# A change to a kernel

A Trainium2 kernel in raw Bass. Each change is traced through the code before it is run; then its result is given, and at the end why.

## The inputs

From the reference program:

~~~python
kernel_name = 'mk_conv_preact_d2_conv_nchw512_r2_f55387'
~~~

The reference program's inputs, by name, type and shape:

~~~text
x: float32 [16, 256, 32, 32]
L0_conv_conv_w: float32 [64, 256, 1, 1]
L0_conv_conv_b: float32 [64]
L0_conv_conv_k_w: float32 [1, 2, 1, 1]
L0_conv_conv_k_b: float32 [1]
L0_conv_conv_k2_w: float32 [1, 2, 1, 1]
L0_conv_conv_k2_b: float32 [1]
L0_conv_conv_kernel_w: float32 [25, 1, 1, 1]
L0_conv_conv_kernel_b: float32 [25]
L0_conv_conv_kernel2_w: float32 [9, 1, 1, 1]
L0_conv_conv_kernel2_b: float32 [9]
L0_conv_adap_bias: float32 [64]
L0_conv_atrous_bias: float32 [64]
L0_conv_fuse_w: float32 [256, 128, 1, 1]
L0_conv_fuse_b: float32 [256]
L1_conv_Wq: float32 [256, 256]
L1_conv_Wkv: float32 [512, 256]
L1_conv_Wout_w: float32 [256, 256]
L1_conv_Wout_b: float32 [256]
L1_conv_rel_h: float32 [31, 16]
L1_conv_rel_w: float32 [31, 16]
~~~

## The kernel

This version passes the check below. Parts that the changes do not touch are left out, as marked.

~~~python
from contextlib import ExitStack
import numpy as np
import concourse.bass as bass
from concourse import mybir
F32 = mybir.dt.float32
BF16 = mybir.dt.bfloat16
ALU = mybir.AluOpType
ACT = mybir.ActivationFunctionType
AX = mybir.AxisListType
N, C, H, W = 16, 256, 32, 32
HW = H * W
HALF = HW // 2
NC2 = C // 128
CM = 64
GROUP = 8
EPS = 1e-5
BATCH = 4
BATCHES = N // BATCH
LO, HI = slice(0, 64), slice(64, 128)
PITCH = 17
QUADS = 9
PLANE = QUADS * PITCH
SPLIT = 8
FCH = SPLIT * PLANE
IMG = CM * FCH
SET = 16 * PLANE
GROUPS = 16
KROWS = 128
LEAD = 4
RUN = GROUPS * PLANE
COPY = RUN + LEAD
WCOL = 2 * 4 * 2 * 2
WIDE = WCOL * 4
WALL = GROUPS * WIDE
PALL = GROUPS * WCOL
WIN = 16
KEYS = WIN * WIN
IN0, IN1 = 8, 24
MORE, LESS = ((0, 0), (0, 1), (2, 1), (3, 1)), ((0, 0), (2, 1), (3, 1))
ACT_UNITS = [MORE, LESS, LESS, MORE]
XS_BEFORE = [0, 8, 14, 20, 28]
CHAINS = [(0, 4), (4, 8), (8, 12), (12, 14), (14, 16)]
WHOLE = 8
COLS = {}
_at = 0
for _name, _n in (("gmat", 128), ("fw", 256), ("sel", KROWS), ("mask16", GROUPS), ("wk", WCOL), ("bk", WCOL),
                  ("on", WCOL), ("mask4", 4), ("mix", 6), ("cb", 1), ("yb", 1), ("fb", NC2), ("wb", NC2)):
    COLS[_name] = slice(_at, _at + _n)
    _at += _n
COLUMNS = _at
def build(nc, x, cw_t, columns, wkv, wout_t, out):
    with ExitStack() as ctx:
        def sb(name, shape, dt=F32):
            return ctx.enter_context(nc.sbuf_tensor(name, shape, dt))
        def pb(name, cols):
            return ctx.enter_context(nc.psum_tensor(name, [128, cols], F32))
        def sem(name):
            return ctx.enter_context(nc.semaphore(name))
        fd = nc.dram_tensor("fd", [N * IMG], F32)
        xs = sb("xs", [128, N * NC2 * HW])
        fc = [sb(f"fc{b}", [128, COPY]) for b in range(2)]
        reg = sb("reg", [128, 3072 + WALL + 96])
        yt = reg[:, 0:1024]
        y2 = [reg[:, 1024:2048], reg[:, 2048:3072]]
        wa = sb("wa", [128, WALL])
        wbuf = [wa[:, :], reg[:, 3072:3072 + WALL]]
        own = sb("own", [128, 5 * FCH])
        slots = [reg[:, q * FCH:(q + 1) * FCH] for q in range(3)] + \
                [own[:, q * FCH:(q + 1) * FCH] for q in range(5)]
        junkt = sb("junkt", [128, 1024])
        wsc = [junkt[:, 512 * b:512 * (b + 1)].rearrange("p (c j m) -> p c j m", c=NC2, j=BATCH) for b in range(2)]
        junk = [junkt[:, 512 * b:512 * (b + 1)].bitcast(BF16) for b in range(2)]
        junkl = [wa[:, 512 * b:512 * (b + 1)].bitcast(BF16) for b in range(2)]
        pre = [sb(f"pre{b}", [128, PALL]) for b in range(2)]
        sv = sb("sv", [128, N * GROUPS * 2])
        at = sb("at", [128, NC2 * C])
        cst = sb("cst", [128, COLUMNS])
        cwt = sb("cw", [128, NC2 * 128])
        cw = cwt[:, :].rearrange("p (c m) -> p c m", c=NC2)
        gmat, fw, fb, wb, cb = (cst[:, COLS[k]] for k in ("gmat", "fw", "fb", "wb", "cb"))
        yb, mixv = cst[:, COLS["yb"]], cst[:, COLS["mix"]]
        sel, mask16 = cst[0:64, COLS["sel"]], cst[0:64, COLS["mask16"]]
        wkc, bkc, onc, mask4 = (cst[0:KROWS, COLS[k]] for k in ("wk", "bk", "on", "mask4"))
        wv, wot = reg[:, 3672:4184], reg[:, 4184:4696]
        sx = reg[0:64, 4696:5208].rearrange("p (n g v) -> p n g v", n=N, v=2)
        sm = sb("sm", [128, 624])
        cut = [0]
        def small(n):
            cut[0] += n
            return sm[:, cut[0] - n:cut[0]]
        mv = small(2 * NC2 * N).rearrange("p (n c s) -> p n c s", n=N, c=NC2)
        gm = small(NC2 * N).rearrange("p (c n) -> p c n", c=NC2)
# ... lines 93 to 100 left out
        s12 = small(32).rearrange("p (v n) -> p v n", v=2)
        dk = small(WCOL)[0:KROWS]
        nwb, nwk, nwk4 = small(NC2), small(NC2), small(NC2)
        minus_half = small(NC2 * BATCH)
# ... lines 105 to 108 left out
        vec = small(4 * NC2 * N).rearrange("p (n c w) -> p n c w", n=N, c=NC2)
        bs = sb("bs", [128, 8 * NC2 * 9])
        l1 = cwt[:, :]
        mean4, l1v, e2, l1r = (l1[:, 8 * k:8 * k + 8] for k in range(4))
        w1 = l1[:, 32:80].rearrange("p (m a b) -> p m a b", a=2, b=3)
        cen = l1[:, 80:112].rearrange("p (m w) -> p m w", w=4)
        gnw = [l1[:, 112 + 32 * b:144 + 32 * b].rearrange("p (c j w) -> p c j w", c=NC2, j=BATCH) for b in range(2)]
        pt0, pt12 = pb("pt0", HALF), pb("pt12", HW)
        pt = [pt0[:, :], pt12[:, 0:HALF], pt12[:, HALF:HW]]
        pf = [pb(f"pf{c}", HW) for c in range(NC2)]
# ... lines 119 to 123 left out
        s_fw = [sem(f"f_written{n}") for n in range(N)]
        s_cp = [sem(f"copies_landed{b}") for b in range(2)]
# ... lines 126 to 135 left out
        s_atm, s_at = sem("attention_product_done"), sem("attention_matrix_ready")
        s_gmm, s_fb = sem("g_product_done"), sem("fusion_bias_ready")
        s_sx, s_smm, s_sv = sem("masked_scales_ready"), sem("scales_spread"), sem("scales_ready")
        s_p0, s_w0 = sem("first_taps_computed"), sem("first_taps_ready")
        s_pre, s_w = sem("taps_computed"), sem("taps_ready")
        s_tap, s_t1, s_y2 = sem("half_tapped"), sem("half_transposed"), sem("y_ready")
        s_fuse, s_add = sem("channels_fused"), sem("x1_ready")
        s_sq, s_bs = sem("squares_ready"), sem("block_sums_ready")
# ... lines 144 to 147 left out
        def plane(n, c):
            return xs[:, (n * NC2 + c) * HW:(n * NC2 + c + 1) * HW]
        def image(ap):
            return ap.rearrange("p (r c) -> p r c", c=W)
        def inner_part(engine, n, c):
            img = image(plane(n, c))
            for b in range(2):
                rows = img[:, IN0 + 8 * b:IN0 + 8 * b + 8, IN0:IN1].rearrange("p r (b c) -> p r b c", b=2)
                add = vec[:, n, c, 2 * b:2 * b + 2].unsqueeze(1).unsqueeze(3)
                ins = engine.tensor_tensor(rows, rows, add.to_broadcast([128, 8, 2, 8]), ALU.add)
            return ins
        def wgroup(n, g, r):
            return wbuf[n % 2][0:KROWS, g * WIDE + r * 64:g * WIDE + (r + 1) * 64]
        def wchannel(n, c4):
            cols = wbuf[n % 2][0:KROWS, :].rearrange("p (k t o c) -> p k t o c", t=2, o=16, c=2)
            return cols[:, :, c4 // 2, :, c4 % 2]
        def taps_of(n):
            return pre[n % 2][0:KROWS, :].rearrange("p (k o) -> p k o", o=16)
        x_v = x.rearrange("n (c p) h w -> p (n c) (h w)", p=128)
        out_v = out.rearrange("n (c p) h w -> p (n c) (h w)", p=128)
        block = ctx.enter_context(nc.Block())
        @block.sync
        def _(sp):
            for n in range(N):
                sp.dma_start(xs[:, n * NC2 * HW:(n + 1) * NC2 * HW].rearrange("p (c f) -> p c f", c=NC2),
                             x_v[:, n * NC2:(n + 1) * NC2, :]).then_inc(s_x[n], 16)
            sp.dma_start(wv.rearrange("p (k c) -> p k c", k=2),
                         wkv[C:2 * C, :].rearrange("(k p) c -> p k c", p=128)).then_inc(s_attw, 16)
            sp.dma_start(wot.rearrange("p (k o) -> p k o", k=2),
                         wout_t.rearrange("(k p) o -> p k o", p=128)).then_inc(s_attw, 16)
            def write_f(n):
                sp.wait_ge(s_fev, n // 2 + 1)
                m = 64 * (n % 2)
                sp.dma_start(bass.AP(fd, n * IMG, [[PLANE, CM], [CM * PLANE, SPLIT], [1, PLANE]]),
                             slots[n // 2][m:m + CM, :].rearrange("p (h f) -> p h f", h=SPLIT)).then_inc(s_fw[n], 16)
            def copies(n):
                sp.wait_ge(s_fw[n], 16)
                if n >= 2:
                    sp.wait_ge(s_tap, 2 * (n - 2) + 2)
                for k in range(3):
                    sp.dma_start(fc[n % 2][k:k + 125:4, LEAD - k:LEAD - k + RUN],
                                 bass.AP(fd, n * IMG, [[SET, 32], [1, RUN]])).then_inc(s_cp[n % 2], 16)
            def store_rows(n, r0, r1):
                src = xs[:, n * NC2 * HW:(n + 1) * NC2 * HW].rearrange("p (c f) -> p c f", c=NC2)
                sp.dma_start(out_v[:, n * NC2:(n + 1) * NC2, r0 * W:r1 * W],
                             src[:, :, r0 * W:r1 * W]).then_inc(s_store, 16)
            def outer(n):
                sp.wait_ge(s_add, 2 * n + 2 + (n == N - 1))
                store_rows(n, 0, IN0)
                store_rows(n, IN1, H)
            def whole(n):
                sp.wait_ge(s_inner, n + 1)
                store_rows(n, 0, H)
            def inner_rows(n):
                sp.wait_ge(s_inner, n + 1)
                store_rows(n, IN0, IN1)
            for n in range(4):
                write_f(n)
            sp.wait_ge(s_fcz, 2)
            copies(0)
            copies(1)
# ... lines 209 to 226 left out
            inner_rows(13)
            sp.wait_ge(s_innerd, 2)
            store_rows(15, IN0, IN1)
            sp.wait_ge(s_inner, 15)
            sp.wait_ge(s_innera, 1)
            store_rows(14, IN0, IN1)
            sp.wait_ge(s_store, 16 * (8 + 3 * 8))
        @block.gpsimd
        def _(pool):
            steps = [0]
            def link(ins):
                steps[0] += 1
                ins.then_inc(s_pool, 1)
                pool.wait_ge(s_pool, steps[0])
            pool.memset(minus_half, -0.5)
            link(pool.memset(epsc, EPS))
            pool.memset(reg[:, 0:3 * FCH], 0.0).then_inc(s_zero, 1)
            pool.memset(own[:, :], 0.0).then_inc(s_zero, 1)
            def power(k):
                pool.wait_ge(s_var, k + 1)
                pool.tensor_tensor(rstds[k % 2], vareps, minus_half, ALU.pow).then_inc(s_rstd, 1)
            def scaled_weights(k):
                pool.wait_ge(s_rstd, k + 1)
                if k == BATCHES - 1:
                    pool.wait_ge(s_gm, BATCHES)
                if k == 0:
                    pool.wait_ge(s_cw, 16)
                if k >= 2:
                    pool.wait_ge(s_fmm, 2 * (k - 1))
                r = rstds[k % 2].rearrange("p (j c) -> p j c", c=NC2)
                pool.tensor_tensor(wsc[k % 2], cw[:, :, 0:CM].unsqueeze(2).to_broadcast([128, NC2, BATCH, CM]),
                                   r.rearrange("p j c -> p c j").unsqueeze(3).to_broadcast([128, NC2, BATCH, CM]),
                                   ALU.mult).then_inc(s_wsc, 1)
            for k in range(BATCHES):
                power(k)
                scaled_weights(k)
                if k < 2:
                    pool.memset(fc[k][:, :], 0.0).then_inc(s_fcz, 1)
            pool.wait_ge(s_w0, 2)
            def taps(n):
                if n == 1:
                    pool.wait_ge(s_sv, 1)
                if n == 2:
                    pool.wait_ge(s_sv, 2)
                    pool.wait_ge(s_w0, 2)
                if n >= 3:
                    pool.wait_ge(s_w, n - 2)
                dst = pre[n % 2][0:KROWS, :].rearrange("p (g k v) -> p g k v", g=GROUPS, v=2)
                scale = sv[0:KROWS, n * 32:(n + 1) * 32].rearrange("p (g v) -> p g v", v=2)
                link(pool.tensor_tensor(dst, wkc.rearrange("p (k v) -> p k v", v=2).unsqueeze(1).to_broadcast(
                    [KROWS, GROUPS, 16, 2]), scale.unsqueeze(2).to_broadcast([KROWS, GROUPS, 16, 2]), ALU.mult))
                flat = pre[n % 2][0:KROWS, :].rearrange("p (g k) -> p g k", g=GROUPS)
                pool.tensor_tensor(flat, flat, dk.unsqueeze(1).to_broadcast([KROWS, GROUPS, WCOL]),
                                   ALU.add).then_inc(s_pre, 1)
            def channel_sums(k):
                i0, i1 = CHAINS[k]
                cols = slice(NC2 * i0, NC2 * i1)
                pool.wait_ge(s_add, 2 * i1)
                pool.tensor_tensor(accq[:, 0, cols].rearrange("p (n c) -> p n c", c=NC2),
                                   raw[:, cols].rearrange("p (n c) -> p n c", c=NC2),
                                   nwk.unsqueeze(1).to_broadcast([128, i1 - i0, NC2]), ALU.add).then_inc(s_acc, 1)
# ... lines 288 to 301 left out
            def window_means(k):
# ... lines 303 to 312 left out
                pool.tensor_tensor(gnw[k % 2].rearrange("p c j w -> p j c w")[:, js],
                                   cen[:, 0:m].rearrange("p (j c) w -> p j c w", c=NC2),
                                   l1r[:, 0:m].rearrange("p (j c) -> p j c", c=NC2).unsqueeze(3).to_broadcast(
                                       [128, i1 - i0, NC2, 4]), ALU.mult).then_inc(s_gnw, 1)
            def inner(n):
                for k, (i0, i1) in enumerate(CHAINS):
                    if n == i0:
                        pool.wait_ge(s_vev, k + 1)
                inner_part(pool, n, 0)
                inner_part(pool, n, 1).then_inc(s_inner, 1)
# ... lines 323 to 343 left out
        def _(act):
            act.dma_start(cst[:, :], columns).then_inc(s_const, 16)
            act.dma_start(cw, cw_t.rearrange("(c p) m -> p c m", p=128)).then_inc(s_cw, 16)
            def x_sums(k, u):
                j, c = ACT_UNITS[k][u]
                n = k * BATCH + j
                act.wait_ge(s_x[n], 16)
                if k >= 2 and u == 0:
                    act.wait_ge(s_gout, k - 1)
                for e, (func, scale, dst) in enumerate(((ACT.Copy, 1.0 / HW, mv[:, n, c, 0:1]),
                                                        (ACT.Square, HW ** -0.5, gin[k % 2][:, j, c, 1:2]))):
                    m = XS_BEFORE[k] + 2 * u + e
                    if m >= 2:
                        act.wait_ge(s_xs, m - 1)
                    act.activation(junkl[m % 2], plane(n, c), func, scale=scale, accum_out=dst).then_inc(s_xs, 1)
            def store_f(q):
                k, p = q // 2, q % 2
                act.wait_ge(s_fmm, q + 1)
                act.wait_ge(s_fbias, 2 * (k + 1))
                if q == 0:
                    act.wait_ge(s_zero, 2)
                bias = fbias[:, 2 * (k % 2) + p:2 * (k % 2) + p + 1]
                src = fbank[q][:, :].rearrange("p (a b u s) -> p b s a u", b=4, u=16, s=2)
                dst = slots[q].rearrange("p (h s k w) -> p h s k w", h=4, s=2, w=PITCH)
                for col in range(2):
                    act.activation(dst[:, 2:4, col, 0:8, 1:17], src[:, 0:2, col], ACT.Relu, bias=bias)
                    ins = act.activation(dst[:, 0:2, col, 1:9, 1:17], src[:, 2:4, col], ACT.Relu, bias=bias)
                ins.then_inc(s_fev, 1)
            def taps(n):
                act.wait_ge(s_pre, n)
                if n == 1:
                    act.wait_ge(s_fw[4], 16)
                    act.wait_ge(s_fw[5], 16)
                    act.wait_ge(s_smm, 2)
                if n >= 2:
                    act.wait_ge(s_tap, 2 * (n - 2) + 2)
                for c4 in range(4):
                    ins = act.activation(wchannel(n, c4), taps_of(n), ACT.Relu, scale=mask4[:, c4:c4 + 1])
                ins.then_inc(s_w, 1)
            def inner_vectors(k):
                i0, i1 = CHAINS[k]
                act.wait_ge(s_vec, k + 1)
                src = px[:, 64:96].rearrange("p (c j w) -> p c j w", c=NC2, j=BATCH)[:, :, 0:i1 - i0]
                act.activation(vec[:, i0:i1].rearrange("p n c w -> p c n w"), src, ACT.Copy).then_inc(s_vev, 1)
            def squares(n):
                for c in range(NC2):
                    m = NC2 * n + c
# ... lines 391 to 393 left out
                    if m == NC2 * N - 1:
                        inner_vectors(3)
                        for h, total in enumerate((accq[:, 1, m:m + 1], acch[:, 1:2])):
                            act.wait_ge(s_add, m + 1 + h)
                            cols = slice(h * HALF, (h + 1) * HALF)
                            act.activation(junk[m % 2][:, cols], plane(n, c)[:, cols], ACT.Square, bias=nwb[:, c:c + 1],
                                           accum_out=total).then_inc(s_sq, 1)
                        return
                    act.activation(junk[m % 2], plane(n, c), ACT.Square, bias=nwb[:, c:c + 1],
                                   accum_out=accq[:, 1, m:m + 1]).then_inc(s_sq, 1)
            def group_stats(k):
                m = NC2 * (CHAINS[k][1] - CHAINS[k][0])
                act.wait_ge(s_l1g, k + 1)
                if k:
                    act.wait_ge(s_gnw, k)
                act.activation(mean4[:, 0:m], px[:, 0:m], ACT.Copy, scale=KEYS / HW)
                act.activation(l1v[:, 0:m], px[:, 0:m], ACT.Square, scale=1.0 / HW)
                act.activation(e2[:, 0:m], px[:, 8:8 + m], ACT.Identity, scale=1.0 / HW,
                               bias=epsc).then_inc(s_l1e, 1)
            for u in range(4):
# ... lines 414 to 419 left out
            x_sums(2, 1)
            x_sums(2, 2)
            for u in range(4):
                x_sums(3, u)
            for q in range(2, 5):
                store_f(q)
            act.wait_ge(s_atm, 1)
            act.activation(at[:, :], pf[0][:, 0:HALF], ACT.Copy, scale=1.0 / KEYS).then_inc(s_at, 1)
            act.wait_ge(s_p0, 1)
            for c4 in (3,):
                ins = act.activation(wchannel(0, c4), taps_of(0), ACT.Relu, scale=mask4[:, c4:c4 + 1])
            ins.then_inc(s_w0, 1)
            store_f(5)
            store_f(6)
            taps(1)
            store_f(7)
            for n in range(1, N):
                if n + 1 < N:
                    taps(n + 1)
                for k, when in ((0, 5), (1, 9), (2, 13), (3, 15)):
                    if n == when:
# ... lines 441 to 453 left out
        def _(dve):
            steps = [0]
            def link(ins):
                steps[0] += 1
                ins.then_inc(s_dve, 1)
                dve.wait_ge(s_dve, steps[0])
            def x_stats(k, units):
                for j, c in units:
                    n = k * BATCH + j
                    dve.wait_ge(s_x[n], 16)
                    for h in range(2):
                        ins = dve.bn_stats(bst[:, j, c, h, :], plane(n, c)[:, h * HALF:(h + 1) * HALF])
                link(ins)
                for j, c in units:
                    ins = dve.bn_aggr(mv[:, k * BATCH + j, c, :], bst[:, j, c, :, :].rearrange("p h s -> p (h s)"))
                link(ins)
            def group_sums(k):
                m = mv[:, k * BATCH:(k + 1) * BATCH, :, :]
                g = gin[k % 2]
                parts = ((slice(1, 4), 0), (slice(1, 2) if ACT_UNITS[k] is MORE else slice(0, 2), 1))
                for js, c in parts:
                    ins = dve.tensor_tensor(g[:, js, c, 1], m[:, js, c, 0], m[:, js, c, 0], ALU.mult)
                link(ins)
                for js, c in parts:
                    ins = dve.tensor_tensor(g[:, js, c, 1], g[:, js, c, 1], m[:, js, c, 1], ALU.add)
                link(ins)
                dve.wait_ge(s_xs, XS_BEFORE[k + 1])
                dve.tensor_copy(g[:, :, :, 0], m[:, :, :, 0]).then_inc(s_gin, 1)
            def variance(k):
                dve.wait_ge(s_gout, k + 1)
                v = vareps.rearrange("p (j c) -> p j c", c=NC2)
                link(dve.tensor_copy(gflat, px[:, 0:16]))
                link(dve.tensor_tensor(v, gout[:, :, :, 0], gout[:, :, :, 0], ALU.mult))
                link(dve.tensor_tensor(v, gout[:, :, :, 1], v, ALU.subtract))
                dve.tensor_scalar(vareps, vareps, EPS, None, ALU.add).then_inc(s_var, 1)
            def scale(k):
                dve.wait_ge(s_rstd, k + 1)
                r = rstds[k % 2].rearrange("p (j c) -> p j c", c=NC2)
                dve.tensor_tensor(gmr.rearrange("p c j -> p j c"), gout[:, :, :, 0], r, ALU.mult).then_inc(s_gmr, 1)
                g = gm[:, :, k * BATCH:(k + 1) * BATCH]
                m = mv[:, k * BATCH:(k + 1) * BATCH, :, 0].rearrange("p j c -> p c j")
                link(dve.tensor_tensor(g, m, r.rearrange("p j c -> p c j"), ALU.mult))
                dve.wait_ge(s_gmr, k + 1)
                dve.tensor_tensor(g, g, gmr, ALU.subtract).then_inc(s_gm, 1)
            def f_bias(k):
                dve.wait_ge(s_pbias, k + 1)
                if k >= 2:
                    dve.wait_ge(s_fev, 2 * (k - 1))
                f = fbias[:, 2 * (k % 2):2 * (k % 2) + 2]
                for parts, first in ((LO, 0), (HI, 1)):
                    dve.tensor_scalar(f[parts, :], pt0[parts, first:4:2], -1.0, cb[parts, :],
                                      ALU.mult, ALU.add).then_inc(s_fbias, 1)
            def constants():
                dve.wait_ge(s_const, 16)
# ... lines 508 to 524 left out
            for k in range(BATCHES):
# ... lines 526 to 528 left out
                if k >= 1:
                    scale(k - 1)
                x_stats(k, ((1, 1),))
                if k >= 1:
# ... lines 533 to 535 left out
            variance(3)
            scale(3)
            dve.wait_ge(s_gmm, 1)
            link(dve.tensor_scalar(gall, px[:, 64:64 + N], cb, 0.0, ALU.add, ALU.max))
            link(dve.reduce_sum(gsum, gall, AX.X))
            link(dve.tensor_scalar(kdom, kmean, gsum, None, ALU.mult))
            for v in range(2):
                ins = dve.tensor_scalar(s12[:, v, :], gall, mixv[:, 3 * v:3 * v + 1], kdom[:, v:v + 1], ALU.mult, ALU.add)
            link(ins)
            def masked(n0, n1):
                dve.tensor_tensor(sx[:, n0:n1], mask16.unsqueeze(1).unsqueeze(3).to_broadcast([64, n1 - n0, GROUPS, 2]),
                                  s12[0:64, :, n0:n1].rearrange("p v n -> p n v").unsqueeze(2).to_broadcast(
                                      [64, n1 - n0, GROUPS, 2]), ALU.mult).then_inc(s_sx, 1)
            masked(0, 2)
            masked(2, N)
            dve.wait_ge(s_smm, 1)
            dve.tensor_copy(sv[0:KROWS, 0:64], px[0:KROWS, 0:64]).then_inc(s_sv, 1)
            dve.wait_ge(s_sv, 1)
            dst = pre[0][0:KROWS, :].rearrange("p (g k v) -> p g k v", g=GROUPS, v=2)
            scale0 = sv[0:KROWS, 0:32].rearrange("p (g v) -> p g v", v=2)
            link(dve.tensor_tensor(dst, wkc.rearrange("p (k v) -> p k v", v=2).unsqueeze(1).to_broadcast(
                [KROWS, GROUPS, 16, 2]), scale0.unsqueeze(2).to_broadcast([KROWS, GROUPS, 16, 2]), ALU.mult))
            flat = pre[0][0:KROWS, :].rearrange("p (g k) -> p g k", g=GROUPS)
            dve.tensor_tensor(flat, flat, dk.unsqueeze(1).to_broadcast([KROWS, GROUPS, WCOL]), ALU.add).then_inc(s_p0, 1)
            dve.wait_ge(s_p0, 1)
            for c4 in (0, 1, 2):
                ins = dve.tensor_scalar(wchannel(0, c4), taps_of(0), mask4[:, c4:c4 + 1], 0.0, ALU.mult, ALU.max)
            ins.then_inc(s_w0, 1)
            dve.wait_ge(s_smm, 2)
            dve.tensor_copy(sv[0:KROWS, 64:512], pf[0][0:KROWS, HALF + 64:HW]).then_inc(s_sv, 1)
            f_bias(3)
            dve.tensor_tensor(fb, pt[0][:, 96:96 + NC2], fb, ALU.add).then_inc(s_fb, 1)
            dve.wait_ge(s_fb, 1)
            def transpose_half(n, h):
                i = 2 * n + h
                dve.wait_ge(s_tap, i + 1)
                if n == 0:
                    dve.wait_ge(s_fw[0], 16)
                    dve.wait_ge(s_fw[1], 16)
                else:
                    dve.wait_ge(s_y2, n)
                dve.transpose(yt[:, h * HALF:(h + 1) * HALF], pt[i % 3]).then_inc(s_t1, 1)
            def order_image(n):
                dve.wait_ge(s_t1, 2 * n + 2)
                if n < 2:
                    for q in range(2, 6):
                        dve.wait_ge(s_fw[q], 16)
                else:
                    dve.wait_ge(s_fuse, 2 * (n - 2) + 2)
                src = yt.rearrange("p (s k q m) -> p k q s m", s=8, k=4, m=4)
                dst = y2[n % 2].rearrange("p (k a r u s) -> p k r s a u", k=4, a=2, r=4, s=2)
                for k in range(4):
                    ins = dve.transpose(dst[:, k], src[:, k])
                ins.then_inc(s_y2, 1)
            def add(n, c):
                m = NC2 * n + c
                dve.wait_ge(s_fuse, m + 1)
                dve.scalar_tensor_tensor(out=plane(n, c), in0=pf[c][:, :], scalar=fb[:, c:c + 1], in1=plane(n, c),
                                         op0=ALU.add, op1=ALU.add, accum_out=raw[:, m:m + 1]).then_inc(s_add, 1)
            def block_sums(n, c):
                m = NC2 * n + c
                dve.wait_ge(s_add, m + 1)
                src = image(plane(n, c))[:, 4:28, 4:28].rearrange("p (a r) (b c) -> p a b r c", a=3, b=3)
                if n >= 8:
                    dve.wait_ge(s_gnw, 1 if n < 12 else 2)
                dve.reduce_sum(bs[:, 9 * (m % 16):9 * (m % 16) + 9].rearrange("p (a b) -> p a b", a=3), src, AX.XY).then_inc(s_bs, 1)
            for n in range(N):
# ... lines 603 to 641 left out
            dve.tensor_tensor(gnw[0].rearrange("p c j w -> p j c w")[:, 0:2], c3,
                              l1r[:, 0:4].rearrange("p (j c) -> p j c", c=NC2).unsqueeze(3).to_broadcast(
                                  [128, 2, NC2, 4]), ALU.mult).then_inc(s_gnw, 1)
            dve.wait_ge(s_vev, 5)
            inner_part(dve, 15, 0).then_inc(s_innerd, 1)
            inner_part(dve, 15, 1).then_inc(s_innerd, 1)
        @block.tensor
        def _(pe):
            pe.wait_ge(s_const, 16)
            pe.wait_ge(s_cw, 16)
            def groups(k):
                pe.wait_ge(s_gin, k + 1)
                pe.matmul(px[:, 0:16], gmat, gin[k % 2].rearrange("p j c s -> p (j c s)"),
                          start=True, stop=True).then_inc(s_gout, 1)
            def shifts(k):
                pe.wait_ge(s_gmr, k + 1)
                for c in range(NC2):
                    mm = pe.matmul(pt0[:, 0:4], cw[:, c, :], gmr[:, c, :], start=(c == 0), stop=(c == NC2 - 1))
                mm.then_inc(s_pbias, 1)
            def f_pair(q, halves=(0, 1)):
                k, p = q // 2, q % 2
                pe.wait_ge(s_wsc, k + 1)
                if q == 7:
                    pe.wait_ge(s_at, 1)
                    pe.wait_ge(s_sv, 2)
                elif q >= 3:
                    pe.wait_ge(s_fev, q - 2 if q < 6 else q - 1)
                for h in halves:
                    for c in range(NC2):
                        for m, parts in enumerate((LO, HI)):
                            mm = pe.matmul(fbank[q][parts, h * HALF:(h + 1) * HALF], wsc[k % 2][:, c, 2 * p + m, :],
                                           plane(2 * q + m, c)[:, h * HALF:(h + 1) * HALF],
                                           start=(c == 0), stop=(c == NC2 - 1))
                if halves[-1]:
                    mm.then_inc(s_fmm, 1)
            groups(0)
            shifts(0)
# ... lines 679 to 693 left out
            for c in range(NC2):
                for e in range(NC2):
                    mm = pe.matmul(pf[0][:, C * c:C * (c + 1)], wv[:, C * e + 128 * c:C * e + 128 * (c + 1)],
                                   wot[:, C * e:C * (e + 1)], start=(e == 0), stop=(e == NC2 - 1))
            mm.then_inc(s_atm, 1)
            pe.wait_ge(s_gm, BATCHES)
            for c in range(NC2):
                mm = pe.matmul(px[:, 64:64 + N], cw[:, c, :], gm[:, c, :], start=(c == 0), stop=(c == NC2 - 1))
            mm.then_inc(s_gmm, 1)
            shifts(3)
            for c in range(NC2):
                pe.matmul(pt0[:, 96 + c:97 + c], fw[:, 128 * c:128 * (c + 1)], yb, start=True, stop=True)
            pe.wait_ge(s_sx, 1)
            flat = reg[0:64, 4696:5208]
            pe.matmul(px[0:KROWS, 0:64], sel, flat[:, 0:64], start=True, stop=True).then_inc(s_smm, 1)
            f_pair(5, (1,))
            pe.wait_ge(s_sx, 2)
            pe.matmul(pf[0][0:KROWS, HALF + 64:HW], sel, flat[:, 64:512], start=True, stop=True).then_inc(s_smm, 1)
            f_pair(6)
            f_pair(7)
            def taps(n, h):
                i = 2 * n + h
                if h == 0:
                    pe.wait_ge(s_cp[n % 2], 48 * (n // 2 + 1))
                    if n == 0:
                        pe.wait_ge(s_w0, 2)
                        pe.wait_ge(s_fb, 1)
                    else:
                        pe.wait_ge(s_w, n)
                if i == 1:
                    pe.wait_ge(s_fev, 6)
                if i >= 3:
                    pe.wait_ge(s_t1, i - 2)
                for s in range(4):
                    for r in range(2):
                        for j in range(2):
                            g = 8 * h + 2 * s + j
                            o = LEAD + g * PLANE + r * PITCH
                            rhs = fc[n % 2][0:KROWS, o:o + 8 * PITCH].rearrange("p (k w) -> p k w", w=PITCH)[:, :, 0:16]
                            mm = pe.matmul(pt[i % 3][64 * j:64 * j + 64, 128 * s:128 * s + 128], wgroup(n, g, r), rhs,
                                           start=(r == 0), stop=(r == 1), tile_position=(0, 64 * j))
                mm.then_inc(s_tap, 1)
            def fuse(n, c):
                if c == 0:
                    pe.wait_ge(s_y2, n + 1)
                if n == 0:
                    pe.wait_ge(s_fev, 2 * BATCHES - c)
                else:
                    pe.wait_ge(s_add, 2 * n - 1 + c)
                for h in range(2):
                    mm = pe.matmul(pf[c][:, h * HALF:(h + 1) * HALF], fw[:, 128 * c:128 * (c + 1)],
                                   y2[n % 2][:, h * HALF:(h + 1) * HALF], start=True, stop=True)
                    if h == 0 and (n, c) == (N - 1, 1):
                        mm.then_inc(s_fuse, 1)
                mm.then_inc(s_fuse, 1)
            def group_product(k):
                i0, i1 = CHAINS[k]
                pe.wait_ge(s_acc, k + 1)
                pe.wait_ge(s_sq, 2 * i1 + (i1 == N))
                if k:
                    pe.wait_ge(s_vev, k)
                m = NC2 * (i1 - i0)
                dst = px[:, 0:16].rearrange("p (e m) -> p e m", e=2)
                mm = pe.matmul(dst[:, :, 0:m], gmat, accq[:, :, NC2 * i0:NC2 * i1], start=True, stop=i1 < N)
                if i1 == N:
                    mm = pe.matmul(dst[:, :, m - 1:m], gmat, acch.unsqueeze(2), start=False, stop=True)
                mm.then_inc(s_l1g, 1)
            def attention(k):
                pe.wait_ge(s_gnw, k + 1)
                size = 4 * (CHAINS[k][1] - CHAINS[k][0])
                for o in range(NC2):
                    for c in range(NC2):
                        src = gnw[k % 2].rearrange("p c j w -> p c (j w)")[:, c, 0:size]
                        mm = pe.matmul(px[:, 64 + 16 * o:64 + 16 * o + size], at[:, C * c + 128 * o:C * c + 128 * (o + 1)],
                                       src, start=(c == 0), stop=(c == NC2 - 1))
                mm.then_inc(s_vec, 1)
            for n in range(N):
                taps(n, 0)
                taps(n, 1)
                for k, when in ((0, 5), (1, 9), (2, 13), (3, 15)):
                    if n == when:
                        group_product(k)
                    if n == when + 1:
                        attention(k)
                if n >= 1:
                    fuse(n - 1, 0)
                    fuse(n - 1, 1)
            fuse(N - 1, 0)
            fuse(N - 1, 1)
            attention(3)
            group_product(4)
            attention(4)
def kernel(**inputs):
    import concourse.bacc as bacc
    from concourse.bass_utils import run_bass_kernel_spmd as run
    a = {k: np.ascontiguousarray(v) for k, v in inputs.items()}
    w1, w2 = a["L0_conv_conv_kernel_w"].reshape(5, 5), a["L0_conv_conv_kernel2_w"].reshape(3, 3)
    b1, b2 = a["L0_conv_conv_kernel_b"].reshape(5, 5), a["L0_conv_conv_kernel2_b"].reshape(3, 3)
    wk, bk, on = (np.zeros((128, 2, 4, 2, 2), np.float32) for _ in range(3))
    mask4 = np.zeros((128, 4), np.float32)
    for c4 in range(4):
        for ph in range(4):
            for e in range(6):
                p = 4 * (8 * ph + 4 * (e % 2) + c4) + e // 2
                mask4[p, c4] = 1.0
                for r in range(2):
                    for rho in range(4):
                        for sig in range(2):
                            dy, dx = ph + 4 * r - rho, e - sig
                            if 0 <= dy <= 4 and 0 <= dx <= 4:
                                o = (p, r, rho, sig)
                                wk[o][0], bk[o][0], on[o][0] = w1[dy, dx], b1[dy, dx], 1.0
                                if dy % 2 == 0 and dx % 2 == 0:
                                    wk[o][1], bk[o][1], on[o][1] = w2[dy // 2, dx // 2], b2[dy // 2, dx // 2], 1.0
    row = np.arange(128)
    sel = np.zeros((128, KROWS), np.float32)
    mask16 = np.zeros((128, GROUPS), np.float32)
    for q in range(CM):
        mask16[q, q % GROUPS] = 1.0
        for k in range(3):
            sel[q, 4 * (q // GROUPS) + k:KROWS:16] = 1.0
    perm = 4 * (np.arange(CM) % GROUPS) + np.arange(CM) // GROUPS
    group_mean = (row[:, None] // GROUP == row[None, :] // GROUP).astype(np.float32) / GROUP
    j, t, s, v, c = row // 64, row // 32 % 2, row // 4 % 8, row // 2 % 2, row % 2
    order = v * CM + 4 * (2 * s + j) + 2 * t + c
    fw_t = a["L0_conv_fuse_w"].reshape(C, 2 * CM).T[order]
    y_bias = np.concatenate([a["L0_conv_adap_bias"], a["L0_conv_atrous_bias"]])[order].reshape(128, 1)
    mix = np.concatenate([a["L0_conv_conv_k_w"].reshape(-1), a["L0_conv_conv_k_b"],
                          a["L0_conv_conv_k2_w"].reshape(-1), a["L0_conv_conv_k2_b"]])
    conv_b = a["L0_conv_conv_b"][perm].reshape(CM, 1)
    cw_t = a["L0_conv_conv_w"].reshape(CM, C)[perm].T
    parts = {"gmat": group_mean, "fw": fw_t, "sel": sel, "mask16": mask16, "wk": wk.reshape(128, -1),
             "bk": bk.reshape(128, -1), "on": on.reshape(128, -1), "mask4": mask4, "mix": np.tile(mix, (128, 1)),
             "cb": np.concatenate([conv_b, conv_b], 0), "yb": y_bias,
             "fb": a["L0_conv_fuse_b"].reshape(NC2, 128).T, "wb": a["L1_conv_Wout_b"].reshape(NC2, 128).T}
    arrays = {
        "x": a["x"],
        "cw_t": np.concatenate([cw_t, cw_t], 1),
        "columns": np.concatenate([parts[k] for k in COLS], 1),
        "wkv": a["L1_conv_Wkv"],
        "wout_t": a["L1_conv_Wout_w"].T,
    }
    arrays = {k + "_dram": np.ascontiguousarray(v) for k, v in arrays.items()}
    nc = bacc.Bacc("TRN2", target_bir_lowering=False, num_devices=1, dynamic_dma_scratch_size=2048)
    args = [nc.dram_tensor(k, v.shape, mybir.dt.from_np(v.dtype), kind="ExternalInput").ap()
            for k, v in arrays.items()]
    out = nc.dram_tensor("out_dram", (N, C, H, W), F32, kind="ExternalOutput").ap()
    build(nc, *args, out)
    return run(nc, [arrays], core_ids=[0]).results[0]["out_dram"]
~~~

## The check

Each version is built for the chip and then run in the instruction-level simulator with its race detector on. The run must end, and the outputs must be finite and agree with the reference within bounds. A version can fail by a data race, a semaphore race, a deadlock, NaN or inf, wrong values, a read of memory that it has not written, or a refusal by the build. The simulator fills memory that was never written with NaN and refuses most reads of bytes that still belong to an earlier tile.

## Change 1, to the kernel above

~~~diff
--- before.py
+++ after.py
@@ -30,7 +30,7 @@
 RUN = GROUPS * PLANE
 COPY = RUN + LEAD
 WCOL = 2 * 4 * 2 * 2
-WIDE = WCOL * 4
+WIDE = WCOL * 2
 WALL = GROUPS * WIDE
 PALL = GROUPS * WCOL
 WIN = 16
@@ -44,7 +44,7 @@
 COLS = {}
 _at = 0
 for _name, _n in (("gmat", 128), ("fw", 256), ("sel", KROWS), ("mask16", GROUPS), ("wk", WCOL), ("bk", WCOL),
-                  ("on", WCOL), ("mask4", 4), ("mix", 6), ("cb", 1), ("yb", 1), ("fb", NC2), ("wb", NC2)):
+                  ("on", WCOL), ("mask2", 2), ("mix", 6), ("cb", 1), ("yb", 1), ("fb", NC2), ("wb", NC2)):
     COLS[_name] = slice(_at, _at + _n)
     _at += _n
 COLUMNS = _at
@@ -59,7 +59,7 @@
         fd = nc.dram_tensor("fd", [N * IMG], F32)
         xs = sb("xs", [128, N * NC2 * HW])
         fc = [sb(f"fc{b}", [128, COPY]) for b in range(2)]
-        reg = sb("reg", [128, 3072 + WALL + 96])
+        reg = sb("reg", [128, 5216])
         yt = reg[:, 0:1024]
         y2 = [reg[:, 1024:2048], reg[:, 2048:3072]]
         wa = sb("wa", [128, WALL])
@@ -80,7 +80,7 @@
         gmat, fw, fb, wb, cb = (cst[:, COLS[k]] for k in ("gmat", "fw", "fb", "wb", "cb"))
         yb, mixv = cst[:, COLS["yb"]], cst[:, COLS["mix"]]
         sel, mask16 = cst[0:64, COLS["sel"]], cst[0:64, COLS["mask16"]]
-        wkc, bkc, onc, mask4 = (cst[0:KROWS, COLS[k]] for k in ("wk", "bk", "on", "mask4"))
+        wkc, bkc, onc, mask2 = (cst[0:KROWS, COLS[k]] for k in ("wk", "bk", "on", "mask2"))
         wv, wot = reg[:, 3672:4184], reg[:, 4184:4696]
         sx = reg[0:64, 4696:5208].rearrange("p (n g v) -> p n g v", n=N, v=2)
         sm = sb("sm", [128, 624])
@@ -156,11 +156,10 @@
                 add = vec[:, n, c, 2 * b:2 * b + 2].unsqueeze(1).unsqueeze(3)
                 ins = engine.tensor_tensor(rows, rows, add.to_broadcast([128, 8, 2, 8]), ALU.add)
             return ins
-        def wgroup(n, g, r):
-            return wbuf[n % 2][0:KROWS, g * WIDE + r * 64:g * WIDE + (r + 1) * 64]
-        def wchannel(n, c4):
-            cols = wbuf[n % 2][0:KROWS, :].rearrange("p (k t o c) -> p k t o c", t=2, o=16, c=2)
-            return cols[:, :, c4 // 2, :, c4 % 2]
+        def wgroup(n, t, g, r):
+            return wbuf[n % 2][64 * t:64 * t + 64, g * WIDE + r * 32:g * WIDE + (r + 1) * 32]
+        def wchannel(n, c):
+            return wbuf[n % 2][0:KROWS, :].rearrange("p (k o c) -> p k o c", o=16, c=2)[:, :, :, c]
         def taps_of(n):
             return pre[n % 2][0:KROWS, :].rearrange("p (k o) -> p k o", o=16)
         x_v = x.rearrange("n (c p) h w -> p (n c) (h w)", p=128)
@@ -177,13 +176,14 @@
                          wout_t.rearrange("(k p) o -> p k o", p=128)).then_inc(s_attw, 16)
             def write_f(n):
                 sp.wait_ge(s_fev, n // 2 + 1)
-                m = 64 * (n % 2)
-                sp.dma_start(bass.AP(fd, n * IMG, [[PLANE, CM], [CM * PLANE, SPLIT], [1, PLANE]]),
-                             slots[n // 2][m:m + CM, :].rearrange("p (h f) -> p h f", h=SPLIT)).then_inc(s_fw[n], 16)
+                for t in range(2):
+                    m = 64 * (n % 2) + 32 * t
+                    sp.dma_start(bass.AP(fd, n * IMG + 16 * SET * t, [[PLANE, 32], [2 * SET, SPLIT], [1, PLANE]]),
+                                 slots[n // 2][m:m + 32, :].rearrange("p (h f) -> p h f", h=SPLIT)).then_inc(s_fw[n], 16)
             def copies(n):
-                sp.wait_ge(s_fw[n], 16)
+                sp.wait_ge(s_fw[n], 32)
                 if n >= 2:
-                    sp.wait_ge(s_tap, 2 * (n - 2) + 2)
+                    sp.wait_ge(s_tap, n - 1)
                 for k in range(3):
                     sp.dma_start(fc[n % 2][k:k + 125:4, LEAD - k:LEAD - k + RUN],
                                  bass.AP(fd, n * IMG, [[SET, 32], [1, RUN]])).then_inc(s_cp[n % 2], 16)
@@ -372,13 +372,13 @@
             def taps(n):
                 act.wait_ge(s_pre, n)
                 if n == 1:
-                    act.wait_ge(s_fw[4], 16)
-                    act.wait_ge(s_fw[5], 16)
+                    act.wait_ge(s_fw[4], 32)
+                    act.wait_ge(s_fw[5], 32)
                     act.wait_ge(s_smm, 2)
                 if n >= 2:
-                    act.wait_ge(s_tap, 2 * (n - 2) + 2)
-                for c4 in range(4):
-                    ins = act.activation(wchannel(n, c4), taps_of(n), ACT.Relu, scale=mask4[:, c4:c4 + 1])
+                    act.wait_ge(s_tap, n - 1)
+                for c in range(2):
+                    ins = act.activation(wchannel(n, c), taps_of(n), ACT.Relu, scale=mask2[:, c:c + 1])
                 ins.then_inc(s_w, 1)
             def inner_vectors(k):
                 i0, i1 = CHAINS[k]
@@ -426,9 +426,7 @@
             act.wait_ge(s_atm, 1)
             act.activation(at[:, :], pf[0][:, 0:HALF], ACT.Copy, scale=1.0 / KEYS).then_inc(s_at, 1)
             act.wait_ge(s_p0, 1)
-            for c4 in (3,):
-                ins = act.activation(wchannel(0, c4), taps_of(0), ACT.Relu, scale=mask4[:, c4:c4 + 1])
-            ins.then_inc(s_w0, 1)
+            act.activation(wchannel(0, 1), taps_of(0), ACT.Relu, scale=mask2[:, 1:2]).then_inc(s_w0, 1)
             store_f(5)
             store_f(6)
             taps(1)
@@ -558,28 +556,26 @@
             flat = pre[0][0:KROWS, :].rearrange("p (g k) -> p g k", g=GROUPS)
             dve.tensor_tensor(flat, flat, dk.unsqueeze(1).to_broadcast([KROWS, GROUPS, WCOL]), ALU.add).then_inc(s_p0, 1)
             dve.wait_ge(s_p0, 1)
-            for c4 in (0, 1, 2):
-                ins = dve.tensor_scalar(wchannel(0, c4), taps_of(0), mask4[:, c4:c4 + 1], 0.0, ALU.mult, ALU.max)
-            ins.then_inc(s_w0, 1)
+            dve.tensor_scalar(wchannel(0, 0), taps_of(0), mask2[:, 0:1], 0.0, ALU.mult, ALU.max).then_inc(s_w0, 1)
             dve.wait_ge(s_smm, 2)
             dve.tensor_copy(sv[0:KROWS, 64:512], pf[0][0:KROWS, HALF + 64:HW]).then_inc(s_sv, 1)
             f_bias(3)
             dve.tensor_tensor(fb, pt[0][:, 96:96 + NC2], fb, ALU.add).then_inc(s_fb, 1)
             dve.wait_ge(s_fb, 1)
-            def transpose_half(n, h):
-                i = 2 * n + h
-                dve.wait_ge(s_tap, i + 1)
+            def transpose_half(n, t):
+                i = 2 * n + t
+                dve.wait_ge(s_tap, n + 1)
                 if n == 0:
-                    dve.wait_ge(s_fw[0], 16)
-                    dve.wait_ge(s_fw[1], 16)
+                    dve.wait_ge(s_fw[0], 32)
+                    dve.wait_ge(s_fw[1], 32)
                 else:
                     dve.wait_ge(s_y2, n)
-                dve.transpose(yt[:, h * HALF:(h + 1) * HALF], pt[i % 3]).then_inc(s_t1, 1)
+                dve.transpose(yt[:, t * HALF:(t + 1) * HALF], pt[i % 3]).then_inc(s_t1, 1)
             def order_image(n):
                 dve.wait_ge(s_t1, 2 * n + 2)
                 if n < 2:
                     for q in range(2, 6):
-                        dve.wait_ge(s_fw[q], 16)
+                        dve.wait_ge(s_fw[q], 32)
                 else:
                     dve.wait_ge(s_fuse, 2 * (n - 2) + 2)
                 src = yt.rearrange("p (s k q m) -> p k q s m", s=8, k=4, m=4)
@@ -711,27 +707,27 @@
             pe.matmul(pf[0][0:KROWS, HALF + 64:HW], sel, flat[:, 64:512], start=True, stop=True).then_inc(s_smm, 1)
             f_pair(6)
             f_pair(7)
-            def taps(n, h):
-                i = 2 * n + h
-                if h == 0:
-                    pe.wait_ge(s_cp[n % 2], 48 * (n // 2 + 1))
-                    if n == 0:
-                        pe.wait_ge(s_w0, 2)
-                        pe.wait_ge(s_fb, 1)
-                    else:
-                        pe.wait_ge(s_w, n)
-                if i == 1:
+            def taps(n):
+                pe.wait_ge(s_cp[n % 2], 48 * (n // 2 + 1))
+                if n == 0:
+                    pe.wait_ge(s_w0, 2)
+                    pe.wait_ge(s_fb, 1)
                     pe.wait_ge(s_fev, 6)
-                if i >= 3:
-                    pe.wait_ge(s_t1, i - 2)
+                else:
+                    pe.wait_ge(s_w, n)
+                if n >= 2:
+                    pe.wait_ge(s_t1, 2 * n - 1)
                 for s in range(4):
                     for r in range(2):
-                        for j in range(2):
-                            g = 8 * h + 2 * s + j
-                            o = LEAD + g * PLANE + r * PITCH
-                            rhs = fc[n % 2][0:KROWS, o:o + 8 * PITCH].rearrange("p (k w) -> p k w", w=PITCH)[:, :, 0:16]
-                            mm = pe.matmul(pt[i % 3][64 * j:64 * j + 64, 128 * s:128 * s + 128], wgroup(n, g, r), rhs,
-                                           start=(r == 0), stop=(r == 1), tile_position=(0, 64 * j))
+                        for j in range(4):
+                            for t in range(2):
+                                g = 4 * s + j
+                                o = LEAD + g * PLANE + r * PITCH
+                                rhs = fc[n % 2][64 * t:64 * t + 64, o:o + 8 * PITCH].rearrange(
+                                    "p (k w) -> p k w", w=PITCH)[:, :, 0:16]
+                                mm = pe.matmul(pt[(2 * n + t) % 3][32 * j:32 * j + 32, 128 * s:128 * s + 128],
+                                               wgroup(n, t, g, r), rhs, start=(r == 0), stop=(r == 1),
+                                               tile_position=(64 * t, 32 * j))
                 mm.then_inc(s_tap, 1)
             def fuse(n, c):
                 if c == 0:
@@ -768,8 +764,7 @@
                                        src, start=(c == 0), stop=(c == NC2 - 1))
                 mm.then_inc(s_vec, 1)
             for n in range(N):
-                taps(n, 0)
-                taps(n, 1)
+                taps(n)
                 for k, when in ((0, 5), (1, 9), (2, 13), (3, 15)):
                     if n == when:
                         group_product(k)
@@ -790,32 +785,34 @@
     w1, w2 = a["L0_conv_conv_kernel_w"].reshape(5, 5), a["L0_conv_conv_kernel2_w"].reshape(3, 3)
     b1, b2 = a["L0_conv_conv_kernel_b"].reshape(5, 5), a["L0_conv_conv_kernel2_b"].reshape(3, 3)
     wk, bk, on = (np.zeros((128, 2, 4, 2, 2), np.float32) for _ in range(3))
-    mask4 = np.zeros((128, 4), np.float32)
-    for c4 in range(4):
-        for ph in range(4):
-            for e in range(6):
-                p = 4 * (8 * ph + 4 * (e % 2) + c4) + e // 2
-                mask4[p, c4] = 1.0
-                for r in range(2):
-                    for rho in range(4):
-                        for sig in range(2):
-                            dy, dx = ph + 4 * r - rho, e - sig
-                            if 0 <= dy <= 4 and 0 <= dx <= 4:
-                                o = (p, r, rho, sig)
-                                wk[o][0], bk[o][0], on[o][0] = w1[dy, dx], b1[dy, dx], 1.0
-                                if dy % 2 == 0 and dx % 2 == 0:
-                                    wk[o][1], bk[o][1], on[o][1] = w2[dy // 2, dx // 2], b2[dy // 2, dx // 2], 1.0
+    mask2 = np.zeros((128, 2), np.float32)
+    for t in range(2):
+        for c in range(2):
+            for ph in range(4):
+                for e in range(6):
+                    p = 64 * t + 8 * (2 * ph + e % 2) + 4 * c + e // 2
+                    mask2[p, c] = 1.0
+                    for r in range(2):
+                        for rho in range(4):
+                            for sig in range(2):
+                                dy, dx = ph + 4 * r - rho, e - sig
+                                if 0 <= dy <= 4 and 0 <= dx <= 4:
+                                    o = (p, r, rho, sig)
+                                    wk[o][0], bk[o][0], on[o][0] = w1[dy, dx], b1[dy, dx], 1.0
+                                    if dy % 2 == 0 and dx % 2 == 0:
+                                        wk[o][1], bk[o][1], on[o][1] = w2[dy // 2, dx // 2], b2[dy // 2, dx // 2], 1.0
     row = np.arange(128)
     sel = np.zeros((128, KROWS), np.float32)
     mask16 = np.zeros((128, GROUPS), np.float32)
     for q in range(CM):
         mask16[q, q % GROUPS] = 1.0
         for k in range(3):
-            sel[q, 4 * (q // GROUPS) + k:KROWS:16] = 1.0
+            first = 64 * (q // 32) + 4 * (q // GROUPS % 2) + k
+            sel[q, first:first + 64:8] = 1.0
     perm = 4 * (np.arange(CM) % GROUPS) + np.arange(CM) // GROUPS
     group_mean = (row[:, None] // GROUP == row[None, :] // GROUP).astype(np.float32) / GROUP
-    j, t, s, v, c = row // 64, row // 32 % 2, row // 4 % 8, row // 2 % 2, row % 2
-    order = v * CM + 4 * (2 * s + j) + 2 * t + c
+    j, t, s, v, c = row // 32, row // 16 % 2, row // 4 % 4, row // 2 % 2, row % 2
+    order = v * CM + 4 * (4 * s + j) + 2 * t + c
     fw_t = a["L0_conv_fuse_w"].reshape(C, 2 * CM).T[order]
     y_bias = np.concatenate([a["L0_conv_adap_bias"], a["L0_conv_atrous_bias"]])[order].reshape(128, 1)
     mix = np.concatenate([a["L0_conv_conv_k_w"].reshape(-1), a["L0_conv_conv_k_b"],
@@ -823,7 +820,7 @@
     conv_b = a["L0_conv_conv_b"][perm].reshape(CM, 1)
     cw_t = a["L0_conv_conv_w"].reshape(CM, C)[perm].T
     parts = {"gmat": group_mean, "fw": fw_t, "sel": sel, "mask16": mask16, "wk": wk.reshape(128, -1),
-             "bk": bk.reshape(128, -1), "on": on.reshape(128, -1), "mask4": mask4, "mix": np.tile(mix, (128, 1)),
+             "bk": bk.reshape(128, -1), "on": on.reshape(128, -1), "mask2": mask2, "mix": np.tile(mix, (128, 1)),
              "cb": np.concatenate([conv_b, conv_b], 0), "yb": y_bias,
              "fb": a["L0_conv_fuse_b"].reshape(NC2, 128).T, "wb": a["L1_conv_Wout_b"].reshape(NC2, 128).T}
     arrays = {
~~~

### Trace

1. The diff, hunk by hunk.
- WIDE goes from 128 to 64, so WALL is 16*64 = 1024. `mask4` becomes `mask2` (2 columns).
- `reg` is a literal 5216, and `wa` becomes 1024 columns.
- `wgroup(n, t, g, r)` reads 64 partitions and 32 columns. `wchannel(n, c)` has a layout of (k o c).
- `write_f` issues two DMAs of 32 partitions, so s_fw[n] reaches 32. `copies` waits for 32, and for s_tap n-1.
- ACT `taps` makes two activations and waits s_fw 32 and s_tap n-1. The taps of image 0 take one instruction each on ACT and DVE.
- DVE `transpose_half(n, t)` waits s_tap n+1 and s_fw 32. `order_image` waits s_fw 32.
- PE `taps(n)` covers a whole image: 64-row by 32-column tiles, PSUM tensors pt[(2n)%3] and pt[(2n+1)%3], and one s_tap increment. Its s_t1 wait is under `if n >= 2`.
- Host: wk/bk/on rows, mask2, sel and order are changed.

2. Sizes. The old `reg` was 3072+2048+96 = 5216, so it is unchanged. `sx` ends at 5208. wbuf[1] is reg 3072:4096. junkl uses wa 0:512 and 512:1024, which just fits 1024. `wa` shrinks, so space does not grow.

3. Does the DRAM layout still cover an image exactly? PLANE = 153 and SET = 2448. 32 channels at a step of 153 span 4896 = 2*SET, eight splits at 2*SET give 16 sets, and t adds 16*SET. The total is 32 sets = 78336 = IMG, with no overlap and no hole. Set = 16t + 2h + u, with channel q = 32t + 16u + g. `copies` puts set S on partition 4S+k, which is 64t + 8h + 4u + k. The host has `p = 64 * t + 8 * (2 * ph + e % 2) + 4 * c + e // 2`, so h = 2ph + e%2, u = c and k = e//2. These agree.

4. s_fw with two increments of 16. The page on DMA warns that a partial count says nothing about landed data when two DMAs share a semaphore. The printed waits are `copies`, ACT `taps(1)`, `transpose_half(0, .)` and `order_image(0/1)`, and all ask for 32, the full total. Nothing increments s_fw[n] beyond that, so no intermediate value is used.

5. sel. For q=0, k=0: first = 0, and the columns are 0,8,..,56. For q=63, k=2: first = 64+4+2 = 70, and the columns run up to 126. That matches partition 64t+8h+4u+k. Group q%16 comes from mask16. Partitions equal to 3 or 7 modulo 8 keep zero scale and zero mask, and fc there was zeroed by the pool memset.

6. Weight columns. `wchannel` has k = 32 pairs (g,r), o = 16 (rho,sig,v) and c = 2. `taps_of` is [128,32,16], the same shape. `wgroup` takes g*64 + r*32, width 32; the largest end is 15*64+64 = 1024. rhs for g=15, r=1 starts at 4+2295+17 = 2316 and ends at 2452 = COPY. In bounds.

7. Output order. PSUM partition is 32j + 8rho+4sig+2v+c, and the columns are 128s + position. After the first transpose, yt has 8 blocks (t, s) of 128. The second puts (block, m) on the partition: 32j + 16t + 4s + 2v + c. The host uses row//32, row//16%2, row//4%4, and channel 4*(4s+j)+2t+c, with g = 4s+j. The perm gives 4g+2t+c. Consistent.

8. PE tiles and accumulation. Operands start at partition 64t and output at 32j, matching `tile_position=(64 * t, 32 * j)`. The PSUM page says that different row tiles must not write one bank × quadrant at once. For one n the t=0 tile uses pt[2n%3] and t=1 the next one, which are different banks. From image to image, t=1 of n uses index 2n+1 and t=0 of n+1 uses 2n+2, also different. In each quadrant r=0 (start) is followed by r=1 for the same columns before the next s starts, so no open group loses its bits.

9. s_tap counts. taps(n) leaves n+1. The reuse of fc and wbuf by image n needs taps(n-2), whose value is n-1: for n=2 the wait is 1, for n=15 it is 14. Right. DVE waits n+1 before reading either half, which is right too.

10. Reuse of the three PSUM banks. Which transposes must finish before each taps(n)?
- n=0: indexes 0 and 1, fresh; `pe.wait_ge(s_fev, 6)` stands there.
- n=1: t=0 gives index 2, t=1 gives (3)%3 = 0. pt[0] holds half i=0, read by `transpose_half(0, 0)`, so s_t1 >= 1 is needed.
- n=2: indexes 1 and 2, holding i=1 and i=2, so s_t1 >= 3 = 2n-1.
- n=15: indexes 0 and 1, holding i=27 and 28; s_t1 >= 29 = 2n-1.
The guard is `if n >= 2: pe.wait_ge(s_t1, 2 * n - 1)`. At n=1 nothing is waited. The removed code had `if i >= 3: pe.wait_ge(s_t1, i - 2)`, which at i=3 waited for 1.

11. Does another wait of taps(1) imply transpose_half(0,0)? PE waits s_cp[1] >= 48: copies(1) depends on s_fcz and s_fw[1], not on DVE's transpose. PE waits s_w >= 1: ACT taps(1) follows s_pre 1, s_fw[4], s_fw[5], s_smm 2 and store_f(5), store_f(6). Pool's taps(1) waits s_sv 1. None of these derives from s_t1. In the PE loop, taps(1) follows taps(0) directly, since fuse(0,.), which waits s_y2, comes after it. DVE's transpose_half(0,0) starts only after s_tap >= 1, that is, after all of taps(0). So PE writing pt[0] and DVE reading pt[0] are unordered, over the same bank and all quadrants.

12. Deadlock check: taps(n) needs transpose_half(n-1, 0), which needs taps(n-1). That is no cycle in itself. The DVE main loop is left out, so its interleaving is not judged; it cannot add a PE wait in any case.

13. Weighing. Layout, weights, masks, counts and bounds close. The one fault is the missing s_t1 wait at n=1: matmuls of image 1, t=1, into pt[0] against `dve.transpose(yt[:, 0:512], pt[0])` of image 0. No chain of semaphores orders them, so a race detector should report it on any schedule. Changed values would only be a consequence. The forecast is a data race on PSUM.

Verdict before the run: it fails with a data race (chance of passing: 4 in 100).

### Result

The version failed with a data race.

~~~text
PsumBankConflict: PSUM bank conflict (core 0): PE WRITE(pt0) and the earlier PE WRITE(pt0) both use PSUM bank 0, partitions 0-31, and nothing orders them: the earlier instruction is PE instruction #143 and engine PE is only synchronized with PE instructions through #78. PSUM collision: two Tensor Engine matmuls from different row tiles (stationary operands at SBUF partitions 0 and 64, tiling mode 64x32) write the same PSUM bank quadrant (partitions 0-31 and 0-31) without ordering. The PE array runs different row tiles of one tiling mode concurrently; on trn2 this is NRT error 1004 (PSUM_COLLISION) at 4 or more fp32 columns per matmul and silently wrong sums at 1-2 columns.
Prior Instruction I-1601 :  PE Matmult out=[dt.float32@pt0_set+384:[[512, 32], [1, 128]]] in=[dt.float32@fc0_set+1857:[[2452, 64], [17, 8], [1, 16]], dt.float32@wa_set+800:[[1024, 64], [1, 32]]] start_tensor_calc=False stop_tensor_calc=True tile_size=(64, 32) tile_position=(0, 0) 
Current Instruction I-1612 :  PE Matmult out=[dt.float32@pt0_set:[[512, 32], [1, 128]]] in=[dt.float32@fc1_set+156932:[[2452, 64], [17, 8], [1, 16]], dt.float32@reg_set+336896:[[5216, 64], [1, 32]]] start_tensor_calc=True stop_tensor_calc=False tile_size=(64, 32) tile_position=(64, 0) 
~~~

## Trying a fix

Step 10 found it: image 1, t=1 (I-1612, row tile 64) writes pt0 with no s_t1 wait. The message pairs it with image 0's row-tile-0 write, PE #143, before DVE's read; PE is synchronized only through #78. Waiting s_t1 >= 1 orders both hazards.

~~~diff
--- before.py
+++ after.py
@@ -716,5 +716,5 @@
                 else:
                     pe.wait_ge(s_w, n)
-                if n >= 2:
+                if n >= 1:
                     pe.wait_ge(s_t1, 2 * n - 1)
                 for s in range(4):
~~~

At n=1 the wait is for s_t1 >= 1. transpose_half(0, 0) gives that count after s_tap >= 1, so all of taps(0) and the read of pt[0] come first. Later images already have 2 * n - 1, which covers both banks. The transpose needs only taps(0) and s_fw[0], s_fw[1] at 32, so no cycle shows in printed lines. Left-out DVE lines, or a value fault hidden by the early stop, remain the risk; the traced layout closes, so a pass is likely. Chance of passing: 90 in 100.

The patched version passed the check.

The run confirms that the wait at n=1 closes the reported fault and that nothing deadlocks; the patched version was not run on a chip. It cures the fault. It orders one matmul more than it must: image 1's first t=0 matmul writes `pt[2]`, yet now also waits for `transpose_half(0, 0)`. Every later t=0 matmul of image 1 stands behind a t=1 matmul in PE's queue, which needs the wait. In DVE's queue `dve.wait_ge(s_fb, 1)` and earlier waits precede that transpose.

## Why change 1 failed

Queue order does not suffice here: the PSUM page of the Trainium skill says that matmuls of different row tiles must not access one bank at the same time, and that software has to order them. The old code waited for `s_t1` >= 1 at i=3 and used only row tile 0 in its taps. On a chip the version could end in error 1004, which the message gives for 4 or more fp32 columns (128 here), and image 0's half could be overwritten before its transpose (not run).

The trace in hindsight. Steps 10 and 11 decided it. One remark in step 10 is false: it calls indexes 0 and 1 "fresh" at n=0, but `pt0` had held the products of `shifts(3)` and of `fw` with `yb`, which DVE reads before `s_fb`; the wait `pe.wait_ge(s_fb, 1)` in `taps(0)` orders that reuse, so the verdict is not affected. The reported pair is not the one of step 13, which set the matmuls "against `dve.transpose(yt[:, 0:512], pt[0])`": the detector met two PE writes first. Step 8 quoted the row-tile rule but, from image to image, compared only 2n+1 with 2n+2; 2n and 2n+3 are equal modulo 3, which is the reported pair. The numbers 78336, 2452 and 5216 recount correctly, and the pass of the patched version supports the layout steps. Step 12 left the DVE main loop unjudged; the pass settles that doubt in the simulator.

To carry over. When a change moves matmuls to several row tiles over a rotating set of PSUM banks, pair every reuse of a bank across all tiles, the first reuse included, and find the semaphore that orders it after the last read of the old contents. Where the two writers come from different row tiles of one tiling mode and share a quadrant of the bank, the writes themselves need an order too, although both are on PE.
